# Windowed attention with relative bias, group normalisation and a spiking projection

A Trainium2 kernel in raw Bass, and a series of changes to it. Each change is traced through the code, then its result is given.

The kernel keeps all rows of windows in `xc`, normalises each row by channel groups, and projects it to q, k and v with every operand split into a high and a low part. The main loop `run` takes two windows at a time: the tensor engine builds scores in `score_ps` from stacked q and k, adds the relative-position bias from the two f16 parts of `bias_s` through `flip`, and subtracts the row maxima. The scalar engine applies the exponential into `probs` and `p_hi`, GpSimd forms `p_lo` and adds the attention output back into `xc`, and the vector engine makes the low parts of the weights, q, k and v, the maxima and the statistics. A last phase normalises the sums again, projects them with `w_lif` and `b_rows`, and stores one spike unit per sample and row of windows. Explicit semaphores with running counts order the engines and the DMAs.

## The inputs

The reference program's inputs, by name, type and shape:

~~~text
x: float32 [8, 32, 32, 256]
L0_conv_qkv_w: float32 [768, 256]
L0_conv_qkv_b: float32 [768]
L0_conv_bias_table: float32 [225, 16]
L1_conv_W: float32 [256, 256]
L1_conv_b: float32 [256]
~~~

## The kernel

This version passes the check below. Parts that the changes do not touch are left out, as marked.

~~~python
import concourse.bass as bass
from concourse import mybir
from contextlib import ExitStack
import itertools
def swin_attention_then_lif_kernel(nc, image, x, qkv_w, qkv_b, bias_table, lif_w, lif_b, out):
    f32, f32r = mybir.dt.float32, mybir.dt.float32r
    f16, bf16, i32 = mybir.dt.float16, mybir.dt.bfloat16, mybir.dt.int32
    ALU = mybir.AluOpType
    ACT = mybir.ActivationFunctionType
    AX = mybir.AxisListType
    SAMPLES, HEIGHT, WIDTH, C = image
    WIN = 8
    WS = WIN * WIN
    HEADS = bias_table.shape[1]
    D = C // HEADS
    HALVES = C // 128
    WROWS = HEIGHT // WIN
    WCOLS = WIDTH // WIN
    ROWS = SAMPLES * WROWS
    PAIRS = ROWS * 2
    ROWTOK = WCOLS * WS
    QUADS = 4
    QK_SCALE = float(D) ** -0.5
    TAU = 2.0
    EPS = 1e-5
    GROUP = C // 32
    MASK = -100.0
    OUTS = 3 * C + C
    PV_N = 2 * (D + 1)
    WIN_N = QUADS * PV_N
    ctx = ExitStack()
    with ctx:
        def sb(name, shape, dt):
            return ctx.enter_context(nc.sbuf_tensor(name, shape, dt))
        def sem(name):
            return ctx.enter_context(nc.semaphore(name))
        xc = sb("xc", [128, ROWS, HALVES * ROWTOK], f32)
        w_hi = sb("w_hi", [128, HALVES, 3 * C], f32r)
        w_lo = sb("w_lo", [128, HALVES, 3 * C], f32r)
        w_lif = sb("w_lif", [128, HALVES, C], f32)
        b_rows = sb("b_rows", [128, C], f32r)
        b_cols = sb("b_cols", [128, 3 * HALVES], f32)
        ones_r = sb("ones_r", [128, ROWTOK], f32r)
        ident = sb("ident", [128, 128], f32)
        ident_h = sb("ident_h", [128, 128], f16)
        flip = sb("flip", [128, WS], f16)
        group_avg = sb("group_avg", [128, 128], f32)
        pick_max = sb("pick_max", [128, 2 * QUADS, WS], f16)
        bias_s = sb("bias_s", [128, 2, 4, HALVES, QUADS, WS], f16)
        bias_q = sb("bias_q", [128, 4, 2, QUADS * WS], f16)
        x_stats = sb("x_stats", [128, WROWS, HALVES, 6], f32)
        x1_stats = sb("x1_stats", [128, ROWS, HALVES, 6], f32)
        moments = sb("moments", [128, SAMPLES * HALVES, 2], f32)
        neg_mean = sb("neg_mean", [128, (SAMPLES + 1) * HALVES], f32)
        rstd = sb("rstd", [128, (SAMPLES + 1) * HALVES], f32)
        shift = sb("shift", [128, (SAMPLES + 1) * HALVES], f32)
        tiny = [sb(f"tiny{i}", [128, SAMPLES * HALVES], f32) for i in range(8)]
        root_guess = sb("root_guess", [128, SAMPLES * HALVES], i32)
        three_halves = sb("three_halves", [128, SAMPLES * HALVES], f32)
        w_raw = sb("w_raw", [128, HALVES, OUTS], f32)
        bias_sum = w_raw[:, :, :].rearrange("p h (n j) -> p h n j", j=WS)
        bias_raw = sb("bias_raw", [128, WS * HEADS], f32)
        masks = sb("masks", [128, 4, WS], f32)
        bits = sb("bits", [128, 3], i32)
        flags = sb("flags", [128, 2], f32)
        xn = [sb(f"xn{i}", [128, HALVES * ROWTOK], f32) for i in range(2)]
        xn_hi = [sb(f"xn_hi{i}", [128, HALVES * ROWTOK], f32r) for i in range(2)]
        xn_lo = [sb(f"xn_lo{i}", [128, HALVES * ROWTOK], f32r) for i in range(2)]
        q_flat = sb("q_flat", [128, 2, HALVES * ROWTOK], f16)
        k_flat = sb("k_flat", [128, 2, HALVES * ROWTOK], f16)
        q_stack = [sb(f"q_stack{i}", [128, QUADS, HALVES * WCOLS, WS], f16) for i in range(2)]
        k_stack = [sb(f"k_stack{i}", [128, QUADS, HALVES * WCOLS, WS], f16) for i in range(2)]
        v_hi = [sb(f"v_hi{i}", [128, 2, HALVES * QUADS, 2, 2, D + 1], f16) for i in range(WROWS)]
        v_lo = [sb(f"v_lo{i}", [128, 2, HALVES * QUADS, 2, 2, D + 1], f16) for i in range(WROWS)]
        probs = sb("probs", [128, 2 * QUADS, 2, WS], f32)
        p_hi = [sb(f"p_hi{i}", [128, 2 * QUADS, 2, WS], f16) for i in range(2)]
        p_lo = [sb(f"p_lo{i}", [128, 2 * QUADS, 2, WS], f16) for i in range(2)]
        neg_max = sb("neg_max", [128, 128], f16)
        max_rows = [sb(f"max_rows{i}", [128, 128], f16) for i in range(2)]
        b_raw = probs[:, :, :, :].rearrange("p g w i -> p (g w i)")[:, 0:C]
        recip = sb("recip", [128, HALVES, 2, 2 * QUADS], f32)
        attn = [sb(f"attn{i}", [128, HALVES, 2 * QUADS, D], f32) for i in range(2)]
        attn_cm = [sb(f"attn_cm{i}", [128, HALVES, 128], f32) for i in range(2)]
        unit = [sb(f"unit{i}", [128, HALVES * ROWTOK], f32) for i in range(4)]
# ... lines 85 to 87 left out
        max_ps, score_ps, pv_ps, proj_ps = [
            ctx.enter_context(nc.psum_tensor(name, [128, 2, 512], f32))
            for name in ("max_ps", "score_ps", "pv_ps", "proj_ps")]
        banks = [t[:, j, :] for t in (max_ps, score_ps, pv_ps, proj_ps) for j in range(2)]
        w_loaded = sem("w_loaded")
        lif_loaded = sem("lif_loaded")
# ... lines 94 to 96 left out
        setup_act = sem("setup_act")
        setup_dve = sem("setup_dve")
        summed = sem("summed")
        bias_hi_done = sem("bias_hi_done")
# ... lines 101 to 146 left out
        def wait(eng, s, value):
            if not isinstance(value, int) or value > 0:
                eng.wait_ge(s, value)
        def one(tensor, row):
            return tensor[:, bass.ds(row, 1), :].rearrange("p a n -> p (a n)")
        def run(eng, body):
            for s in range(SAMPLES):
                for k in range(BODY):
                    body(s * BODY + k, s * WROWS + k // 2, k, s)
        def stacked_total(row):
            return (row // 2 + 1) * STACKS
        def await_moved(eng, r):
            if r > 0:
                eng.wait_ge(stacked[(r - 1) % 2], stacked_total(r - 1))
        def has_sample(s, ahead):
            return not isinstance(s, int) or s + ahead < SAMPLES
        def is_first(n, lag):
            return isinstance(n, int) and n < lag
        def norm_beside(s, k):
            if has_sample(s, 1):
                return s + 1, (s + 1) * HALVES, HALVES, k
            return SAMPLES, 0, EARLY, k - 3
        def norm_roots(eng, step_done, before, norm, first, width):
            cols = bass.ds(first, width)
            half, product, factor = (tiny[i][:, 0:width] for i in (3, 6, 7))
            roots = [root_guess[:, 0:width].bitcast(f32), tiny[4][:, 0:width], tiny[5][:, 0:width], rstd[:, cols]]
            eng.wait_ge(norm_dve, norm * NORM_STEPS + NORM_STEPS)
            for i in range(NEWTONS):
                done = before + 4 * i
                eng.tensor_tensor(product, roots[i], roots[i], ALU.mult).then_inc(step_done, 1)
                eng.wait_ge(step_done, done + 1)
                eng.tensor_tensor(factor, product, half, ALU.mult).then_inc(step_done, 1)
                eng.wait_ge(step_done, done + 2)
                eng.tensor_tensor(product, three_halves[:, 0:width], factor, ALU.subtract).then_inc(step_done, 1)
                eng.wait_ge(step_done, done + 3)
                eng.tensor_tensor(roots[i + 1], roots[i], product, ALU.mult).then_inc(step_done, 1)
                eng.wait_ge(step_done, done + 4)
            eng.tensor_tensor(shift[:, cols], neg_mean[:, cols], rstd[:, cols], ALU.mult).then_inc(norm_ready, 1)
        def is_last_pair(n):
            return isinstance(n, int) and n == PAIRS - 1
        def is_last_row(row, ahead=1):
            return isinstance(row, int) and row + ahead >= ROWS
        def is_last_y(y):
            return isinstance(y, int) and y == WROWS - 1
        def over_y(eng, body):
            for y in range(WROWS):
                body(y)
        BODY = 2 * WROWS
        LO, HI = 0, 1
        STACKS = 12 * 16
        W_SCALES = ((0, C, QK_SCALE), (C, 2 * C, 1.0), (2 * C, 3 * C, 1.0))
        def bias_by_keys(rows, v, h, e):
            return bias_sum[rows, v % 2, :, :].rearrange("p (h g e) j -> p h e g j", h=HALVES, g=QUADS)[:, h, e, :, ::-1]
        def w_blocks(tile, first, c, ordered):
            if first == 2 * C:
                return [tile[:, c, first:first + C]]
            blocks = [tile[:, c, first + h * 128:first + (h + 1) * 128] for h in range(HALVES)]
            if ordered:
                return [block.rearrange("p (e d g) -> p e d g", e=2, g=QUADS) for block in blocks]
            blocks = [block.rearrange("p (g e d) -> p e d g", g=QUADS, e=2) for block in blocks]
            return [blocks[0], blocks[1][:, ::-1, :, :]]
        NORMS = SAMPLES * HALVES
        EARLY = NORMS - HALVES
        NEWTONS = 3
        NORM_STEPS = 6
        ROOT_STEPS = 4 * NEWTONS
        def v_part(w, e):
            return proj_ps[w * WS:(w + 1) * WS, 0, :].rearrange("p (n e d) -> p n e d", e=2, d=D)[:, :, e, :]
        def v_block(buf, w, e):
            return buf[e * WS:(e + 1) * WS, :, :, w, e, 0:D].rearrange("p t n d -> p (t n) d")
        free_averages = proj_ps[:, 0, 0:2 * NORMS]
        spare_averages = pv_ps[:, 0, 512 - 2 * NORMS:512]
        block = ctx.enter_context(nc.Block())
        @block.sync
        def _(sp):
            for y in range(WROWS):
                sp.dma_start(xc[:, y, :], x[0, :, y, :]).then_inc(first_loaded[y], 16)
            sp.dma_start(w_raw[:, :, 0:3 * C], qkv_w.rearrange("(h p) n -> p h n", p=128)).then_inc(w_loaded, 16)
            span = 2 * WIN - 1
            for yj in range(WIN):
                src = bass.AP(tensor=bias_table.tensor, offset=yj * span * HEADS,
                              ap=[[HEADS, WIN], [span * HEADS, WIN], [1, WIN * HEADS]])
                for part in range(2):
                    rows = slice(part * WS + yj * WIN, part * WS + (yj + 1) * WIN)
                    sp.dma_start(bias_raw[rows, :], src).then_inc(tab_loaded, 16)
            for y in range(WROWS):
                sp.dma_start(xc[:, WROWS + y, :], x[1, :, y, :]).then_inc(x_loaded, 16)
            sp.dma_start(w_lif[:, :, :], lif_w.rearrange("(h p) n -> p h n", p=128)).then_inc(lif_loaded, 16)
            def stack(slot, stacks, term, flat, part):
                for r in range(2):
                    first = r * WS + term * D
                    sp.dma_start(stacks[slot][first:first + D, :, :, :].rearrange("d g n i -> d g (n i)"),
                                 flat[r * WS:(r + 1) * WS, part, :])\
                      .then_inc(stacked[slot], 16)
            def move_q_and_k(slot, r):
# ... lines 242 to 255 left out
            def pair(n, row, k, s):
                if k % 2 == 0 and k < BODY - 2 and has_sample(s, 2):
                    sp.wait_ge(x_loaded, row * 16 + (WROWS if k == 0 else WROWS + 1) * 16)
                    for y in ((0, 1) if k == 0 else (k // 2 + 1,)):
                        sp.dma_start(one(xc, row + (2 * WROWS + y - k // 2)), x[bass.ds(s + 2, 1), :, y, :].rearrange("s p n -> (s p) n"))\
                          .then_inc(x_loaded, 16)
                if k % 2 == 1 and not is_last_row(row, 2):
                    move_q_and_k(k // 2 % 2, row + 2)
            run(sp, pair)
            def store_units(y):
                for t in range(SAMPLES):
                    sp.wait_ge(spike_done, y * SAMPLES + (t + 1))
                    sp.dma_start(out[t, :, bass.ds(y, 1), :].rearrange("p y n -> p (y n)"), one(xc, y + t * WROWS))\
                      .then_inc(stored, 16)
# ... lines 270 to 272 left out
        def _(pool):
# ... lines 274 to 285 left out
            def clear(buf):
                return pool.memset(buf[:, :, :, :, :, :].rearrange("p t n w e d -> p (t n w e d)"), 0.0)
            for buf in (v_hi[0], v_lo[0]):
                clear(buf)
            pool.memset(neg_max[:, :], 0.0).then_inc(const_step, 1)
            def ones_of_values(buf):
                for e in range(2):
                    for t in range(2):
                        last = pool.memset(buf[e * WS:(e + 1) * WS, t, :, :, e, D:D + 1], 1.0)
                return last
            pool.wait_ge(const_step, 7)
            ones_of_values(v_hi[0]).then_inc(const_step, 1)
            pool.wait_ge(const_step, 8)
            def low_part(slot, done):
                pool.wait_ge(xn_hi_done, done)
                pool.tensor_tensor(xn_lo[slot][:, :], xn[slot][:, :], xn_hi[slot][:, :].bitcast(f32), ALU.subtract)\
                    .then_inc(xn_lo_done, 1)
            low_part(0, 1)
            for buf in v_hi[1:] + v_lo[1:]:
                zeroed = clear(buf)
            zeroed.then_inc(const_step, 1)
            low_part(1, 2)
            pool.wait_ge(const_step, 9)
            pool.wait_ge(xn_lo_done, 2)
            for buf in v_hi[1:]:
                last = ones_of_values(buf)
            last.then_inc(const_step, 1)
            def bias_low(v):
                pool.wait_ge(bias_hi_done, v + 1)
                for r, h in itertools.product(range(2), range(HALVES)):
                    half = slice(r * WS, (r + 1) * WS)
                    last = pool.tensor_tensor(bias_s[half, 1, v, h, :, :], bias_by_keys(half, v, h, r ^ h), bias_s[half, 0, v, h, :, :],
                                              ALU.subtract)
                last.then_inc(bias_lo_done, 1)
            pool.wait_ge(const_step, 10)
            bias_low(0)
            bias_low(1)
            pool.wait_ge(bias_lo_done, 2)
            def add_attention(m, row, p):
                pool.wait_ge(attn_kept, m + 1)
                tokens = one(xc, row).rearrange("p (h n) -> p h n", h=HALVES)[:, :, p * 128:(p + 1) * 128]
                pool.tensor_tensor(tokens, tokens, attn_cm[p][:, :, :], ALU.add).then_inc(x1_done, 1)
            def pair(n, row, k, s):
                p = k % 2
                norm, first, width, stage = norm_beside(s, k)
                if p == 0 and not is_last_row(row, 2):
                    low_part(k // 2 % 2, row + 3)
                if stage == 2 and has_sample(s, 1):
                    norm_roots(pool, root_pool, (norm - 1) * ROOT_STEPS, norm, first, width)
                wait(pool, pv_ps_done, n - 1)
                for h in range(HALVES):
                    pool.wait_ge(p_hi_done, n * 2 + (h + 1))
                    quads = slice(h * QUADS, (h + 1) * QUADS)
                    pool.tensor_tensor(p_lo[p][:, quads, :, :].rearrange("p g w i -> p (g w i)"),
                                       probs[:, quads, :, :].rearrange("p g w i -> p (g w i)"),
                                       p_hi[p][:, quads, :, :].rearrange("p g w i -> p (g w i)"), ALU.subtract)\
                        .then_inc(p_lo_done, 1)
                if not is_first(n, 2):
# ... lines 344 to 356 left out
        def _(act):
            act.dma_start(b_cols[:, 2 * HALVES:], qkv_b[:, 2 * HALVES:]).then_inc(b_loaded, 16)
            biases = qkv_b.rearrange("(g e d) c -> e d g c", g=QUADS, e=2)
            for col in range(0, 2 * HALVES, HALVES):
                act.dma_start(b_cols[:, col:col + 1], biases[:, :, :, col:col + 1], allow_slow_non_contiguous=True).then_inc(b_loaded, 16)
                for r in range(2):
                    act.dma_start(b_cols[r * WS:(r + 1) * WS, col + 1:col + 2], biases[1 - r, :, :, col + 1:col + 2],
                                  allow_slow_non_contiguous=True).then_inc(b_loaded, 16)
            act.wait_ge(setup_dve, 1)
            for r in (0, 32):
                act.dma_start(b_raw[r:r + 1, 0:C], lif_b.rearrange("(o c) -> o c", o=1)).then_inc(b_loaded, 16)
            def normed(dst, row, sample, norm, halves=range(HALVES)):
                act.wait_ge(norm_ready, norm)
                for h in halves:
                    col = bass.ds(sample * HALVES + h, 1)
                    last = act.activation(dst[:, h * ROWTOK:(h + 1) * ROWTOK],
                                          one(xc, row)[:, h * ROWTOK:(h + 1) * ROWTOK], ACT.Identity,
                                          bias=shift[:, col], scale=rstd[:, col])
                return last
            def normalise(row, sample, slot, norm, done, halves=range(HALVES)):
                if 0 in halves:
                    wait(act, xn_lo_done, done - 1)
                last = normed(xn[slot], row, sample, norm, halves)
                if HALVES - 1 in halves:
                    last.then_inc(xn_done, 1)
            def xn_high(slot, done):
                act.wait_ge(xn_done, done)
                wait(act, v_ps_done, done - 2)
                act.activation(xn_hi[slot][:, :], xn[slot][:, :], ACT.Copy).then_inc(xn_hi_done, 1)
            def with_bias(flat, first):
                for h in range(HALVES):
                    tok = slice(h * ROWTOK, (h + 1) * ROWTOK)
                    last = act.activation(flat[:, HI, tok], proj_ps[:, first // 2, tok], ACT.Identity,
                                          bias=b_cols[:, first + h:first + h + 1])
                return last
            def q_high(done):
                act.wait_ge(q_ps_done, done)
                await_moved(act, done - 1)
                with_bias(q_flat, 0).then_inc(q_flat_done, 1)
            def k_high(done):
                act.wait_ge(k_ps_done, done)
                await_moved(act, done - 1)
                with_bias(k_flat, HALVES).then_inc(k_hi_done, 1)
            def v_high(slot, done, w):
                act.wait_ge(v_ps_done, done)
                for e in range(2):
                    last = act.activation(v_block(v_hi[slot], w, e), v_part(w, e), ACT.Copy)
                last.then_inc(v_hi_done, 1)
            def bias_high(v):
                act.wait_ge(summed, v + 1)
                heads = bias_sum[:, v % 2, :, :].rearrange("p (h m q e) j -> p h e m q j", h=2, m=2, q=2)
                rows_of = bias_q[:, v, :, :].rearrange("p q (m h j) -> p h m q j", m=2, h=2)
                for r, h in itertools.product(range(2), range(HALVES)):
                    half = slice(r * WS, (r + 1) * WS)
                    last = act.activation(rows_of[half, h, :, :, :], heads[half, h, r ^ h, :, :, :], ACT.Copy)
                last.then_inc(bias_q_done, 1)
                for r, h in itertools.product(range(2), range(HALVES)):
                    half = slice(r * WS, (r + 1) * WS)
                    last = act.activation(bias_s[half, 0, v, h, :, :], bias_by_keys(half, v, h, r ^ h), ACT.Copy)
                last.then_inc(bias_hi_done, 1)
            act.wait_ge(w_loaded, 16)
            for first, end, scale in W_SCALES:
                for c in range(HALVES):
                    for high, raw in zip(w_blocks(w_hi, first, c, True), w_blocks(w_raw, first, c, False)):
                        last = act.activation(high, raw, ACT.Copy, scale=scale)
                last.then_inc(setup_act, 1)
            normalise(0, 0, 0, 1, 0)
            xn_high(0, 1)
            normalise(1, 0, 1, 1, 1)
            act.wait_ge(setup_dve, 3)
            act.activation(b_rows[:, :], b_raw, ACT.Copy).then_inc(setup_act, 1)
            q_high(1)
            xn_high(1, 2)
            k_high(1)
            act.wait_ge(const_step, 8)
            v_high(0, 1, 0)
            v_high(0, 1, 1)
            normalise(2, 0, 0, 1, 2)
            bias_high(0)
            q_high(2)
            k_high(2)
            act.wait_ge(const_step, 10)
            v_high(1, 2, 0)
            v_high(1, 2, 1)
            bias_high(1)
            act.wait_ge(lif_loaded, 16)
            act.activation(w_lif[:, :, :], w_lif[:, :, :], ACT.Copy, scale=1.0 / TAU)
            def keep_attention(m, p):
                wait(act, x1_done, m - 1)
                act.wait_ge(attn_turned, m + 1)
                for h in range(HALVES):
                    last = act.activation(attn_cm[p][:, h, :], proj_ps[:, 1, h * 128:(h + 1) * 128], ACT.Identity,
                                          bias=b_cols[:, 2 * HALVES + h:2 * HALVES + h + 1])
                last.then_inc(attn_kept, 1)
            def unit_normed(y, t):
                wait(act, h_ps_done, y * SAMPLES + (t - 3))
                normed(unit[t % 4], y + t * WROWS, t, SAMPLES + (2 if t == SAMPLES - 1 else 1)).then_inc(unit_ready, 1)
            def pair(n, row, k, s):
# ... lines 455 to 470 left out
                act.wait_ge(max_turned, n + 1)
                act.activation(max_rows[p][:, :].rearrange("p (q i) -> p q i", q=2), max_ps[:, :, 0:WS], ACT.Copy)\
                    .then_inc(max_rows_done, 1)
                if v_now:
                    v_high(nxt, row + 2, 1)
                wait(act, pv_ps_done, n - 1)
                for h in range(HALVES):
                    wait(act, p_lo_done, n * 2 + (h - 1))
                    act.wait_ge(score_ps_done, n * 2 + (h + 1))
                    quads = slice(h * QUADS, (h + 1) * QUADS)
                    act.activation(probs[:, quads, :, :].rearrange("p g w i -> p (g w i)"), score_ps[:, h, :], ACT.Exp)
                    act.activation(p_hi[p][:, quads, :, :].rearrange("p g w i -> p (g w i)"), score_ps[:, h, :], ACT.Exp)\
                       .then_inc(p_hi_done, 1)
                if not is_first(n, 2):
# ... lines 485 to 488 left out
            def lif_units(y):
                for t in range(SAMPLES):
                    if t == (1 if is_first(y, 1) else 2):
                        act.wait_ge(p_lo_done, 2 * PAIRS)
                        act.wait_ge(h_ps_done, y * SAMPLES + 1)
                        act.activation(first_charge, banks[0], ACT.Copy).then_inc(first_done, 1)
                    if is_first(y, 1) and t == 1:
                        for p in range(2):
# ... lines 497 to 503 left out
        def _(dve):
            dve.memset(b_raw, 0.0).then_inc(setup_dve, 1)
            dve.memset(ones_r[:, :].bitcast(f32), 1.0)
            dve.memset(three_halves[:, :], 1.5)
            dve.memset(masks[:, :, :], 0.0).then_inc(setup_dve, 1)
            def row_stats(stats, at, row):
                for h in range(HALVES):
                    last = dve.bn_stats(stats[:, bass.ds(at, 1), h, :].rearrange("p a n -> p (a n)"),
                                        one(xc, row)[:, h * ROWTOK:(h + 1) * ROWTOK])
                return last
            def sample_stats(s):
                for slot in range(4):
                    if s == 0:
                        dve.wait_ge(first_loaded[slot], 16)
                    else:
                        dve.wait_ge(x_loaded, 16 * WROWS)
                    last = row_stats(x_stats, slot, s * WROWS + slot)
                last.then_inc(x_stats_done, 1)
            def step(instruction, norm, number):
                instruction.then_inc(norm_dve, 1)
                dve.wait_ge(norm_dve, norm * NORM_STEPS + number)
            def norm_moments(norm, stats, samples):
                for s in range(samples):
                    for h in range(HALVES):
                        last = dve.bn_aggr(moments[:, s * HALVES + h, :], stats[:, s * WROWS:(s + 1) * WROWS, h, :])
                step(last, norm, 1)
            def norm_means(norm, first, width, averages):
                wait(dve, norm_ready, norm)
                dve.wait_ge(norm_pe, norm * 2 + 1)
                dve.tensor_scalar(neg_mean[:, bass.ds(first, width)], averages[:, 0:width], -1.0, None, ALU.mult)
                step(dve.tensor_tensor(tiny[0][:, 0:width], moments[:, 0:width, 0], averages[:, 0:width], ALU.subtract), norm, 2)
            def norm_spreads(norm, width):
                step(dve.tensor_tensor(tiny[1][:, 0:width], tiny[0][:, 0:width], tiny[0][:, 0:width], ALU.mult), norm, 3)
                step(dve.tensor_tensor(tiny[2][:, 0:width], tiny[1][:, 0:width], moments[:, 0:width, 1], ALU.add), norm, 4)
            def norm_variances(norm, width, averages):
                dve.wait_ge(norm_pe, norm * 2 + 2)
                step(dve.tensor_scalar(tiny[3][:, 0:width], averages[:, NORMS:NORMS + width], EPS, 0.5, ALU.add, ALU.mult),
                     norm, 5)
                dve.tensor_scalar(root_guess[:, 0:width], tiny[3][:, 0:width].bitcast(i32), -0.5, float(0x5f3759df - (1 << 22)),
                                  ALU.mult, ALU.add).then_inc(norm_dve, 1)
# ... lines 544 to 549 left out
            last.then_inc(mask_step, 1)
            dve.wait_ge(setup_dve, 2)
            dve.memset(masks[:, 1, :].rearrange("p (y x) -> p y x", x=WIN)[:, :, WIN // 2:WIN], 1.0)
            dve.memset(masks[:, 2, WS // 2:WS], 1.0).then_inc(mask_step, 1)
# ... lines 554 to 573 left out
            for r in (0, 32):
                last = dve.tensor_scalar(b_raw[r:r + 1, 0:C], b_raw[r:r + 1, 0:C], 1.0 / TAU, None, ALU.mult)
            last.then_inc(setup_dve, 1)
            norm_variances(0, HALVES, free_averages)
            norm_roots(dve, root_dve, 0, 0, 0, HALVES)
            for n, (first, end, scale) in enumerate(W_SCALES):
                dve.wait_ge(setup_act, n + 1)
                for c in range(HALVES):
                    for low, raw, high in zip(w_blocks(w_lo, first, c, True), w_blocks(w_raw, first, c, False), w_blocks(w_hi, first, c, True)):
                        if first > 0:
                            last = dve.tensor_tensor(low, raw, high.bitcast(f32), ALU.subtract)
                        else:
                            for e in range(2):
                                last = dve.scalar_tensor_tensor(low[:, e], raw[:, e], scale, high[:, e].bitcast(f32), ALU.mult, ALU.subtract)
            last.then_inc(setup_dve, 1)
            dve.wait_ge(tab_loaded, 16 * 2 * WIN)
            dve.wait_ge(mask_step, 5)
            dve.wait_ge(setup_dve, 4)
            def bias_variant(v):
                table = bias_raw[:, :].rearrange("p (j h) -> p h j", h=HEADS)[:, :, ::-1]
                wait(dve, bias_lo_done, v - 1)
                wait(dve, bias_q_done, v - 1)
                dve.tensor_tensor(bias_sum[:, v % 2, :, :], table, masks[:, v:v + 1, :].to_broadcast([128, HEADS, WS]), ALU.add)\
                   .then_inc(summed, 1)
            def low_with_bias(flat, first):
                for h in range(HALVES):
                    tok = slice(h * ROWTOK, (h + 1) * ROWTOK)
                    last = dve.scalar_tensor_tensor(flat[:, LO, tok], proj_ps[:, first // 2, tok],
                                                    b_cols[:, first + h:first + h + 1], flat[:, HI, tok], ALU.add, ALU.subtract)
                return last
            def q_low(done):
                dve.wait_ge(q_flat_done, done)
                await_moved(dve, done - 1)
                low_with_bias(q_flat, 0).then_inc(q_lo_done, 1)
            def k_low(done):
                dve.wait_ge(k_hi_done, done)
                await_moved(dve, done - 1)
                low_with_bias(k_flat, HALVES).then_inc(k_lo_done, 1)
            def v_low(slot, done):
                for w in range(2):
                    dve.wait_ge(v_hi_done, 2 * done + (w - 1))
                    for e in range(2):
                        last = dve.tensor_tensor(v_block(v_lo[slot], w, e), v_part(w, e), v_block(v_hi[slot], w, e), ALU.subtract)
                last.then_inc(v_lo_done, 1)
            def maxima(n):
                dve.wait_ge(max_ps_done, n + 1)
                dve.tensor_reduce(neg_max[:, :].rearrange("p (m n) -> p m n", m=2)[:, :, 0:8],
                                  max_ps[:, :, :].rearrange("p m (n j) -> p m n j", j=WS), AX.X, ALU.max,
                                  negate=True).then_inc(neg_max_done, 1)
# ... lines 623 to 642 left out
            dve.wait_ge(setup_act, 4)
            dve.tensor_tensor(b_rows[32:33, :], b_raw[32:33, :], b_rows[32:33, :].bitcast(f32), ALU.subtract).then_inc(rows_done, 1)
            q_low(2)
            k_low(2)
# ... lines 647 to 723 left out
        def _(pe):
            pe.wait_ge(const_step, 4)
            def average_means(norm, width, averages):
                pe.wait_ge(norm_dve, norm * NORM_STEPS + 1)
                pe.matmul(averages[:, 0:width], group_avg[:, :], moments[:, 0:width, 0], start=True, stop=True).then_inc(norm_pe, 1)
            def average_variances(norm, width, averages):
                pe.wait_ge(norm_dve, norm * NORM_STEPS + 4)
                pe.matmul(averages[:, NORMS:NORMS + width], group_avg[:, :], tiny[2][:, 0:width], start=True, stop=True)\
                  .then_inc(norm_pe, 1)
# ... lines 733 to 735 left out
            def project_unit(bank, tokens):
                for h in range(HALVES):
                    dst = bank[:, h * ROWTOK:(h + 1) * ROWTOK]
                    pe.matmul(dst, b_rows[:, h * 128:(h + 1) * 128], ones_r[:, :], start=True, stop=False)
                    for c in range(HALVES):
                        last = pe.matmul(dst, w_lif[:, c, h * 128:(h + 1) * 128], tokens[:, c * ROWTOK:(c + 1) * ROWTOK],
                                         start=False, stop=(c == HALVES - 1))
                return last
            def project_channels(bank, first, high, low):
                for h in range(HALVES):
                    dst = bank[:, h * ROWTOK:(h + 1) * ROWTOK]
                    cols = slice(first + h * 128, first + (h + 1) * 128)
                    for c in range(HALVES):
                        tok = slice(c * ROWTOK, (c + 1) * ROWTOK)
                        pe.matmul(dst, w_hi[:, c, cols], high[:, tok], start=(c == 0), stop=False)
                        pe.matmul(dst, w_hi[:, c, cols], low[:, tok], start=False, stop=False)
                        last = pe.matmul(dst, w_lo[:, c, cols], high[:, tok], start=False, stop=(c == HALVES - 1))
                return last
            def project_tokens(dst, tile, first, slot):
                cols = slice(first, first + C)
                for c in range(HALVES):
                    tok = slice(c * ROWTOK + tile * 128, c * ROWTOK + (tile + 1) * 128)
                    pe.matmul(dst, xn_hi[slot][:, tok], w_hi[:, c, cols], start=(c == 0), stop=False)
                    pe.matmul(dst, xn_hi[slot][:, tok], w_lo[:, c, cols], start=False, stop=False)
                    last = pe.matmul(dst, xn_lo[slot][:, tok], w_hi[:, c, cols], start=False, stop=(c == HALVES - 1))
                return last
            def project_q(slot, r):
                pe.wait_ge(xn_lo_done, r + 1)
                wait(pe, v_lo_done, r)
                project_channels(banks[6], 0, xn_hi[slot], xn_lo[slot]).then_inc(q_ps_done, 1)
            def project_k(slot, r, kept=0):
                wait(pe, attn_kept, kept)
                project_channels(banks[7], C, xn_hi[slot], xn_lo[slot]).then_inc(k_ps_done, 1)
            def project_v(slot, r):
                pe.wait_ge(q_lo_done, r + 1)
                for p in range(2):
                    last = project_tokens(proj_ps[:, 0, p * C:(p + 1) * C], p, 2 * C, slot)
                last.then_inc(v_ps_done, 1)
            def variant(k, w):
                return 2 * (k // 2 == WROWS - 1) + (2 * (k % 2) + w == WCOLS - 1)
            halves = [slice(r * WS, (r + 1) * WS) for r in range(2)]
            stacks_of = [slice(r * WS, r * WS + 3 * D) for r in range(2)]
            def await_max_operands(m, row, k):
                if k % 2 == 0:
                    pe.wait_ge(stacked[k // 2 % 2], stacked_total(row))
                if is_first(m, 8):
                    pe.wait_ge(bias_q_done, variant(k, 1) + 1)
            def max_scores(k):
                slot = k // 2 % 2
                first, last_variant = variant(k, 0), variant(k, 1)
                for r, rows in enumerate(halves):
                    for q, queries in enumerate(halves):
                        biases = bias_q[rows, first:last_variant + 1, q, :]
                        if last_variant == first:
                            biases = biases.to_broadcast([WS, 2, QUADS * WS])
                        pe.matmul(max_ps[queries, r, :].rearrange("p (w n) -> p w n", w=2), ident_h[rows, rows], biases,
                                  start=True, stop=False)
                for w, m, h in itertools.product(range(2), range(2), range(HALVES)):
                    col = ((2 * w + m) * 2 + h) * WS
                    at = h * WCOLS + 2 * (k % 2) + w
                    for r, rows in enumerate(stacks_of):
                        for q, queries in enumerate(halves):
                            last = pe.matmul(max_ps[queries, r, col:col + WS], q_stack[slot][rows, 2 * m + q, at, :],
                                             k_stack[slot][rows, 2 * m + q, at, :],
                                             start=False, stop=(w == 1 and m == 1 and h == 1))
                last.then_inc(max_ps_done, 1)
            def scores(n, row, k):
                slot, p = k // 2 % 2, k % 2
                for g, w in itertools.product(range(QUADS), range(2)):
                    col = (2 * g + w) * WS
                    for h, e in itertools.product(range(HALVES), range(2)):
                        at = h * WCOLS + 2 * p + w
                        rows = stacks_of[e ^ h]
                        pe.matmul(score_ps[halves[e], h, col:col + WS], k_stack[slot][rows, g, at, :], q_stack[slot][rows, g, at, :],
                                  start=(g == 0 and w == 0), stop=False)
                first, last_variant = variant(k, 0), variant(k, 1)
                for part in range(2):
                    for h, e in itertools.product(range(HALVES), range(2)):
                        rows = halves[e ^ h]
                        biases = bias_s[rows, part, first:last_variant + 1, h, :, :].rearrange("p v g i -> p g v i")
                        if last_variant == first:
                            biases = biases.to_broadcast([WS, QUADS, 2, WS])
                        pe.matmul(score_ps[halves[e], h, :].rearrange("p (g w i) -> p g w i", g=QUADS, w=2), flip[rows, :], biases,
                                  start=False, stop=False)
                pe.wait_ge(max_rows_done, n + 1)
                for w, m in itertools.product(range(2), range(2)):
                    for h, e in itertools.product(range(HALVES), range(2)):
                        rows = halves[e ^ h]
                        dst = score_ps[halves[e], h, :].rearrange("p (m q w i) -> p m w q i", m=2, q=2, w=2)[:, m, w, :, :]
                        last = pe.matmul(dst, pick_max[rows, (2 * w + m) * 2 + h, :],
                                         max_rows[p][rows, :].rearrange("p (q i) -> p q i", q=2),
                                         start=False, stop=(w == 1 and m == 1))
                        if w == 1 and m == 1 and e == 1:
                            last.then_inc(score_ps_done, 1)
            def turn_maxima(n):
                pe.wait_ge(neg_max_done, n + 1)
                for q, queries in enumerate(halves):
                    for rows in halves:
                        last = pe.matmul(max_ps[rows, q, 0:WS], neg_max[queries, rows], ident_h[queries, queries], start=True, stop=True)
                last.then_inc(max_turned, 1)
            def weigh_values(m, row, k, beside=None):
                p = k % 2
                pe.wait_ge(p_lo_done, m * 2 + 2)
                if p == 0:
                    pe.wait_ge(v_lo_done, row + 1)
                wait(pe, attn_done, m)
                if beside:
                    beside()
                for h in range(HALVES):
                    cols = pv_ps[:, h, 0:2 * WIN_N].rearrange("p (w g n) -> p w g n", w=2, g=QUADS)
                    for g in range(QUADS):
                        for at, (pp, vv) in enumerate(((p_hi, v_hi), (p_hi, v_lo), (p_lo, v_hi))):
                            last = pe.matmul(cols[:, :, g, :], pp[p][:, h * QUADS + g, :, :].rearrange("p w i -> p (w i)"),
                                             vv[k // 2][:, p, h * QUADS + g, :, :, :].rearrange("p w e d -> p w (e d)"),
                                             start=(at == 0), stop=(at == 2))
                last.then_inc(pv_ps_done, 1)
            def turn_attention(m, p):
                pe.wait_ge(attn_done, m + 1)
                wait(pe, attn_kept, m)
                tokens = attn[p][:, :, :, :].rearrange("p h n d -> p (h n d)")
                for h in range(HALVES):
                    last = pe.transpose(proj_ps[:, 1, h * 128:(h + 1) * 128], tokens[:, h * 128:(h + 1) * 128], ident[:, :])
                last.then_inc(attn_turned, 1)
            pe.wait_ge(setup_dve, 4)
            project_q(0, 0)
            project_k(0, 0)
# ... lines 862 to 869 left out
            def unit_products(m, t):
                pe.wait_ge(unit_ready, m + 1)
                project_unit(banks[t], unit[t % 4]).then_inc(h_ps_done, 1)
# ... lines 873 to 921 left out
def kernel(**inputs):
# ... lines 923 to 940 left out
    for name, array in laid_out.items():
        a = _np.ascontiguousarray(array)
        arrays[f"in_{name}_dram"] = a
        args.append(nc.dram_tensor(f"in_{name}_dram", a.shape, _mybir.dt.from_np(a.dtype), kind="ExternalInput").ap())
    shape = arrays["in_x_dram"].shape
    args.append(nc.dram_tensor("out_0_dram", shape, _mybir.dt.float32, kind="ExternalOutput").ap())
# ... lines 947 to 951 left out
~~~

## The check

Each version is built for the chip and then run in the instruction-level simulator with its race detector on. The run must end, and the outputs must be finite and agree with the reference within bounds. A version can fail by a data race (a PSUM bank conflict among them), a semaphore race, a deadlock, NaN or inf, wrong values, a read of memory that it has not written, or a refusal by the build. The simulator fills memory that was never written with NaN and refuses most reads of bytes that still belong to an earlier tile.

## Change 1, to the kernel above

~~~diff
--- before.py
+++ after.py
@@ -423,7 +423,7 @@
             normalise(0, 0, 0, 1, 0)
             xn_high(0, 1)
             normalise(1, 0, 1, 1, 1)
-            act.wait_ge(setup_dve, 3)
+            act.wait_ge(setup_dve, 4)
             act.activation(b_rows[:, :], b_raw, ACT.Copy).then_inc(setup_act, 1)
             q_high(1)
             xn_high(1, 2)
~~~

The change raises the count of `setup_dve` for which the scalar engine waits before it copies `b_raw` into `b_rows`, from 3 to 4. Two things are to be checked: whether the vector engine can reach its fourth increment of `setup_dve` without anything that the scalar engine issues after this wait, and whether the copy still reads `b_raw` after its scaling and before `probs` reuses those bytes.

`setup_dve` is raised four times on the vector engine: by `dve.memset(b_raw, 0.0)`, by the memset of `masks`, by the 1/TAU scaling of `b_raw`, and by the last write of `w_lo`. Between the third and the fourth stand `norm_variances`, `norm_roots(dve, root_dve, 0, 0, 0, HALVES)` and waits for `setup_act` 1, 2 and 3. The scalar engine reaches the new wait only after `normalise(0, 0, 0, 1, 0)`, which waits for `norm_ready` 1, and that `norm_roots` raises it with its last instruction. The three `setup_act` increments sit in the `W_SCALES` loop, also ahead of the wait. Nothing behind the wait feeds the fourth increment, so no circle closes.

A count of 4 contains the scaling's increment, so the copy reads scaled values. `b_raw` is the first `C` columns of `probs`, which `pair` overwrites with `ACT.Exp`. Ahead of `pair`, `v_high(1, 2, 0)` waits for `v_ps_done` 2. `project_v` for row 1 waits for `q_lo_done` 2, and `q_low(2)` stands behind `dve.wait_ge(setup_act, 4)`. That fourth increment is the copy's own, so the copy has finished before `probs` is written.

Verdict: it passes the check.

Result: the version passed the check.

## Change 2, to the kernel above

~~~diff
--- before.py
+++ after.py
@@ -46,7 +46,7 @@
         flip = sb("flip", [128, WS], f16)
         group_avg = sb("group_avg", [128, 128], f32)
         pick_max = sb("pick_max", [128, 2 * QUADS, WS], f16)
-        bias_s = sb("bias_s", [128, 2, 4, HALVES, QUADS, WS], f16)
+        bias_s = sb("bias_s", [128, 2, 4, QUADS, 2, WS], f16)
         bias_q = sb("bias_q", [128, 4, 2, QUADS * WS], f16)
         x_stats = sb("x_stats", [128, WROWS, HALVES, 6], f32)
         x1_stats = sb("x1_stats", [128, ROWS, HALVES, 6], f32)
@@ -195,8 +195,6 @@
         LO, HI = 0, 1
         STACKS = 12 * 16
         W_SCALES = ((0, C, QK_SCALE), (C, 2 * C, 1.0), (2 * C, 3 * C, 1.0))
-        def bias_by_keys(rows, v, h, e):
-            return bias_sum[rows, v % 2, :, :].rearrange("p (h g e) j -> p h e g j", h=HALVES, g=QUADS)[:, h, e, :, ::-1]
         def w_blocks(tile, first, c, ordered):
             if first == 2 * C:
                 return [tile[:, c, first:first + C]]
@@ -312,10 +310,11 @@
             last.then_inc(const_step, 1)
             def bias_low(v):
                 pool.wait_ge(bias_hi_done, v + 1)
-                for r, h in itertools.product(range(2), range(HALVES)):
-                    half = slice(r * WS, (r + 1) * WS)
-                    last = pool.tensor_tensor(bias_s[half, 1, v, h, :, :], bias_by_keys(half, v, h, r ^ h), bias_s[half, 0, v, h, :, :],
-                                              ALU.subtract)
+                for h in range(HALVES):
+                    half = slice(h * WS, (h + 1) * WS)
+                    last = pool.tensor_tensor(bias_s[half, 1, v, :, :, :].rearrange("p g e i -> p (g e) i"),
+                                              bias_sum[half, v % 2, h * 2 * QUADS:(h + 1) * 2 * QUADS, ::-1],
+                                              bias_s[half, 0, v, :, :, :].rearrange("p g e i -> p (g e) i"), ALU.subtract)
                 last.then_inc(bias_lo_done, 1)
             pool.wait_ge(const_step, 10)
             bias_low(0)
@@ -410,9 +409,10 @@
                     half = slice(r * WS, (r + 1) * WS)
                     last = act.activation(rows_of[half, h, :, :, :], heads[half, h, r ^ h, :, :, :], ACT.Copy)
                 last.then_inc(bias_q_done, 1)
-                for r, h in itertools.product(range(2), range(HALVES)):
-                    half = slice(r * WS, (r + 1) * WS)
-                    last = act.activation(bias_s[half, 0, v, h, :, :], bias_by_keys(half, v, h, r ^ h), ACT.Copy)
+                for h in range(HALVES):
+                    half = slice(h * WS, (h + 1) * WS)
+                    last = act.activation(bias_s[half, 0, v, :, :, :].rearrange("p g e i -> p (g e) i"),
+                                          bias_sum[half, v % 2, h * 2 * QUADS:(h + 1) * 2 * QUADS, ::-1], ACT.Copy)
                 last.then_inc(bias_hi_done, 1)
             act.wait_ge(w_loaded, 16)
             for first, end, scale in W_SCALES:
@@ -811,11 +811,10 @@
                 first, last_variant = variant(k, 0), variant(k, 1)
                 for part in range(2):
                     for h, e in itertools.product(range(HALVES), range(2)):
-                        rows = halves[e ^ h]
-                        biases = bias_s[rows, part, first:last_variant + 1, h, :, :].rearrange("p v g i -> p g v i")
+                        biases = bias_s[halves[h], part, first:last_variant + 1, :, e, :].rearrange("p v g i -> p g v i")
                         if last_variant == first:
                             biases = biases.to_broadcast([WS, QUADS, 2, WS])
-                        pe.matmul(score_ps[halves[e], h, :].rearrange("p (g w i) -> p g w i", g=QUADS, w=2), flip[rows, :], biases,
+                        pe.matmul(score_ps[halves[e], h, :].rearrange("p (g w i) -> p g w i", g=QUADS, w=2), flip[halves[h], :], biases,
                                   start=False, stop=False)
                 pe.wait_ge(max_rows_done, n + 1)
                 for w, m in itertools.product(range(2), range(2)):
~~~

The change re-lays `bias_s` so that partition half `h` holds all eight heads of `h`, and `scores` takes its bias and `flip` rows from `halves[h]`. Two things are to be checked: whether each `bias_s` slice read in `scores` holds the head scored there, and whether all matmuls into one partition half of a `score_ps` bank come from row tiles that may write it without a wait between them.

`bias_sum` numbers heads as 8h + 2g + e. Half `h` of `bias_s` is filled from heads `h * 2 * QUADS` to `(h + 1) * 2 * QUADS`, so its position (g, e) holds head 8h + 2g + e. `scores` reads `bias_s[halves[h], part, first:last_variant + 1, :, e, :]` for `score_ps[halves[e], h, :]`, which is the score of that same head. The values are in the right places.

The first matmuls of `scores` take both operands from `stacks_of[e ^ h]`. For h = 0, e = 1 these are partitions 64 to 111, and the output is partitions 64 to 127 of the bank `score_ps[:, 0, :]`. The bias matmul for h = 0, e = 1 writes 512 columns of that same bank half, with `flip[halves[0], :]` from partitions 0 to 63 as stationary operand. The first wait in `scores`, `pe.wait_ge(max_rows_done, n + 1)`, comes after all the bias matmuls.

The Trainium skill, page "PSUM — Partial Sum Buffer", says that different row tiles may not access one bank at the same time and that software must order them. Nothing does here, so the two writes race. The pair h = 1, e = 1 has the same fault and comes later.

Verdict: it fails with a data race.

Result: the version failed with a data race.

~~~text
PsumBankConflict: PSUM bank conflict (core 0): PE WRITE(score_ps) and the earlier PE WRITE(score_ps) both use PSUM bank 2, partitions 64-95, and nothing orders them: the earlier instruction is PE instruction #144 and engine PE is only synchronized with PE instructions through #110. PSUM collision: two Tensor Engine matmuls from different row tiles (stationary operands at SBUF partitions 64 and 0, tiling mode 64x64) write the same PSUM bank quadrant (partitions 64-127 and 64-127) without ordering. The PE array runs different row tiles of one tiling mode concurrently; on trn2 this is NRT error 1004 (PSUM_COLLISION) at 4 or more fp32 columns per matmul and silently wrong sums at 1-2 columns. Order the two with a semaphore wait, or put them on different banks. (neuron-cc's scheduler fences such pairs, in a pass concourse does not run; Tile serializes the accesses to each PSUM bank.)
[cut]
~~~

## Change 3, to the kernel above

~~~diff
--- before.py
+++ after.py
@@ -410,9 +410,10 @@
                     half = slice(r * WS, (r + 1) * WS)
                     last = act.activation(rows_of[half, h, :, :, :], heads[half, h, r ^ h, :, :, :], ACT.Copy)
                 last.then_inc(bias_q_done, 1)
-                for r, h in itertools.product(range(2), range(HALVES)):
-                    half = slice(r * WS, (r + 1) * WS)
-                    last = act.activation(bias_s[half, 0, v, h, :, :], bias_by_keys(half, v, h, r ^ h), ACT.Copy)
+                for h in range(HALVES):
+                    half = slice(h * WS, (h + 1) * WS)
+                    last = act.activation(bias_s[half, 0, v, :, :, :].rearrange("p g e i -> p (g e) i"),
+                                          bias_sum[half, v % 2, h * 2 * QUADS:(h + 1) * 2 * QUADS, ::-1], ACT.Copy)
                 last.then_inc(bias_hi_done, 1)
             act.wait_ge(w_loaded, 16)
             for first, end, scale in W_SCALES:
~~~

The change makes `bias_high` fill part 0 of `bias_s` with each half's eight heads in table order, in two activations instead of four. Two things are to be checked: whether parts 0 and 1 of `bias_s` sum, at every position that `scores` reads, to the bias of the head scored there, and whether the f16 rounding of what `bias_low` stores keeps that sum within bounds.

In half r, `bias_high` now puts head 8r + 4h + g at position (h, g) of part 0, keys reversed. `scores` reads that position with r = e ^ h, for head 8h + 2g + (r ^ h); the two agree only at r = h = g = 0. `bias_low` still waits for `bias_hi_done` and stores in part 1 `bias_by_keys(half, v, h, r ^ h)`, the scored head, minus what part 0 holds there. The two activations fill all eight positions of both halves, and the matmuls add both parts through the same `flip`. Whatever part 0 holds cancels, and the sum is the scored head's bias.

Part 1 is now a difference between two heads. The Trainium skill, page "GPSIMD Engine Reference", says that ordinary elementwise work there computes in fp32, and the subtraction reads part 0 as stored. The mask is broadcast over all heads, so its -100 drops out, apart from at most 1/32 by which f16 rounds part 0 near -100. The remaining error that matters is the f16 rounding of the difference, at most 1/2048 of it outside f16's subnormals. A difference of 1 moves a logit by under 0.0005 and a softmax weight by about 0.05 percent, which stays within bounds.

Verdict: it passes the check.

Result: the version passed the check.

## Change 4, on top of change 3

~~~diff
--- before.py
+++ after.py
@@ -312,10 +312,11 @@
             last.then_inc(const_step, 1)
             def bias_low(v):
                 pool.wait_ge(bias_hi_done, v + 1)
-                for r, h in itertools.product(range(2), range(HALVES)):
-                    half = slice(r * WS, (r + 1) * WS)
-                    last = pool.tensor_tensor(bias_s[half, 1, v, h, :, :], bias_by_keys(half, v, h, r ^ h), bias_s[half, 0, v, h, :, :],
-                                              ALU.subtract)
+                for h in range(HALVES):
+                    half = slice(h * WS, (h + 1) * WS)
+                    last = pool.tensor_tensor(bias_s[half, 1, v, :, :, :].rearrange("p g e i -> p (g e) i"),
+                                              bias_sum[half, v % 2, h * 2 * QUADS:(h + 1) * 2 * QUADS, ::-1],
+                                              bias_s[half, 0, v, :, :, :].rearrange("p g e i -> p (g e) i"), ALU.subtract)
                 last.then_inc(bias_lo_done, 1)
             pool.wait_ge(const_step, 10)
             bias_low(0)
@@ -410,10 +411,9 @@
                     half = slice(r * WS, (r + 1) * WS)
                     last = act.activation(rows_of[half, h, :, :, :], heads[half, h, r ^ h, :, :, :], ACT.Copy)
                 last.then_inc(bias_q_done, 1)
-                for h in range(HALVES):
-                    half = slice(h * WS, (h + 1) * WS)
-                    last = act.activation(bias_s[half, 0, v, :, :, :].rearrange("p g e i -> p (g e) i"),
-                                          bias_sum[half, v % 2, h * 2 * QUADS:(h + 1) * 2 * QUADS, ::-1], ACT.Copy)
+                for r, h in itertools.product(range(2), range(HALVES)):
+                    half = slice(r * WS, (r + 1) * WS)
+                    last = act.activation(bias_s[half, 0, v, h, :, :], bias_by_keys(half, v, h, r ^ h), ACT.Copy)
                 last.then_inc(bias_hi_done, 1)
             act.wait_ge(w_loaded, 16)
             for first, end, scale in W_SCALES:
~~~

The change returns `bias_high` to four activations through `bias_by_keys` and makes `bias_low` subtract part 0 of `bias_s` from each half's eight heads in table order. Two things are to be checked: whether the two subtractions write every element of part 1 that `scores` reads, and whether parts 0 and 1 sum at each position to the bias of the head scored there.

In pass `h`, `bias_low` writes `bias_s[half, 1, v, :, :, :]`, whose two middle dimensions are `HALVES` and `QUADS`, eight positions of 64 elements. The passes h = 0 and h = 1 cover both partition halves. Every element of part 1 that `scores` reads is therefore written, after `bias_hi_done` and ahead of one `bias_lo_done` increment for each `v`.

`bias_high` puts the f16 value of head 8h + 2g + (r ^ h) at position (h, g) of half r, and `scores`, which reads `halves[e ^ h]`, scores that head there. The merged view in `bias_low` runs over the same positions as 4h + g, while its source `bias_sum[half, v % 2, h * 2 * QUADS:(h + 1) * 2 * QUADS, ::-1]` supplies head 8r + 4h + g. Part 1 is that head minus part 0, so part 0 cancels and the sum becomes the bias of head 8r + 4h + g.

At r = 0, h = 0, g = 1 head 2 is scored with the bias of head 1; at r = 1, h = 0, g = 0 head 1 gets that of head 8. Only r = h = g = 0 agrees. Fifteen of sixteen heads take another head's bias into the softmax, and the output is wrong.

Verdict: it gives wrong values.

Result: the version gave wrong values.

~~~text
output 0 (8, 32, 32, 256): relative error 4.776e-02 (under 2e-2 is asked for); farthest at (0, 19, 25, 121): 4.112358093261719 for 5.656557559967041
~~~

## Change 5, on top of change 3

~~~diff
--- before.py
+++ after.py
@@ -424,7 +424,7 @@
             normalise(0, 0, 0, 1, 0)
             xn_high(0, 1)
             normalise(1, 0, 1, 1, 1)
-            act.wait_ge(setup_dve, 3)
+            act.wait_ge(setup_dve, 4)
             act.activation(b_rows[:, :], b_raw, ACT.Copy).then_inc(setup_act, 1)
             q_high(1)
             xn_high(1, 2)
~~~

The change makes the scalar engine wait for `setup_dve` to reach 4, not 3, before it copies `b_raw` into `b_rows`. Two things are to be checked: whether the copy is still ordered after the scaling of `b_raw` and before any reuse of its bytes in `probs`, and whether the work leading to the fourth `setup_dve` increment needs nothing that the scalar engine issues after this wait.

The scaling of `b_raw` by 1/TAU gives the third increment of `setup_dve` and the last `w_lo` write the fourth; the two memsets give the others. A count of 4 needs all of them, so the copy into `b_rows` reads scaled bytes. It raises `setup_act` to 4, and `dve.wait_ge(setup_act, 4)` stands ahead of `q_low(2)`. `project_v` for row 1 waits for `q_lo_done` 2, and the scalar engine's `v_high(1, 2, 0)` waits for `v_ps_done` 2. All `ACT.Exp` writes to `probs` are in `pair`, behind that call, so the copy finishes before its source bytes are reused.

After the third increment the vector engine runs `norm_variances(0, HALVES, free_averages)` and `norm_roots`, then waits for `setup_act` 1 to 3. Those three come from the scalar engine's `W_SCALES` loop, ahead of the changed wait. `norm_roots` ends by raising `norm_ready` to 1, which `normalise(0, 0, 0, 1, 0)` has already awaited. `bias_high(0)` and `q_high(1)` lie behind the wait, but `bias_variant` is defined and called only after the fourth increment, and `project_q(0, 0)` itself follows `pe.wait_ge(setup_dve, 4)`. The fourth increment depends on neither, so the wait ends.

Verdict: it passes the check.

Result: the version passed the check.
